# A change to a kernel

A Trainium2 kernel in raw Bass for eight cores. Each change is traced through the code before it is run; then its result is given, and at the end why.

## The inputs

From the reference program:

~~~python
kernel_name = 'mk_seq_preln_d1_jaxref_1024_35d2e1'
def setup_inputs(seed: int = 0):
    np.random.seed(seed)
    _w = jnp.asarray
    def _L0_attn_setup():
        import jax, jax.numpy as jnp
        import numpy as np
        EMBED = 1024
        N_HEAD = 16
        HEAD_DIM = EMBED // N_HEAD
        key = jax.random.key(seed)
        ks = jax.random.split(key, 9)
        def xavier(k, shape, fan_in, fan_out):
            bound = float(np.sqrt(6.0 / (fan_in + fan_out)))
            return jax.random.uniform(k, shape, jnp.float32, -bound, bound)
        x = jax.random.normal(ks[0], (4, 2048, EMBED), jnp.float32)
        wq = xavier(ks[1], (N_HEAD, EMBED, HEAD_DIM), EMBED, HEAD_DIM)
        wk = xavier(ks[2], (N_HEAD, EMBED, HEAD_DIM), EMBED, HEAD_DIM)
        wv = xavier(ks[3], (N_HEAD, EMBED, HEAD_DIM), EMBED, HEAD_DIM)
        bq = jnp.zeros((N_HEAD, 1, HEAD_DIM), jnp.float32)
        bk = jnp.zeros((N_HEAD, 1, HEAD_DIM), jnp.float32)
        bv = jnp.zeros((N_HEAD, 1, HEAD_DIM), jnp.float32)
        bnd = 1.0 / float(np.sqrt(EMBED))
        wo = jax.random.uniform(ks[4], (EMBED, EMBED), jnp.float32, -bnd, bnd)
        bo = jax.random.uniform(ks[5], (EMBED,), jnp.float32, -bnd, bnd)
        return {'x': x, 'wq': wq, 'bq': bq, 'wk': wk, 'bk': bk, 'wv': wv, 'bv': bv, 'wo': wo, 'bo': bo}
    _L0_attn_in = _L0_attn_setup()
    def _L0_ffn_setup():
        import jax, jax.numpy as jnp
        import numpy as np
        D_IN, D_HID = (1024, 4096)
        def _ternary(key, shape):
            return jax.random.randint(key, shape, -1, 2).astype(jnp.float32)
        def _tlin(x, w, s):
            return jnp.einsum('bsi,oi->bso', x, w) * s
        key = jax.random.key(seed)
        ks = jax.random.split(key, 12)
        inv = lambda fan: 1.0 / np.sqrt(fan).astype(np.float32)
        return {'x': jax.random.normal(ks[0], (4, 2048, D_IN), dtype=jnp.float32), 'w1_w': _ternary(ks[1], (D_HID, D_IN)), 'w1_s': jax.random.uniform(ks[2], (D_HID,), dtype=jnp.float32) * inv(D_IN), 'w2_w': _ternary(ks[3], (D_HID, D_IN)), 'w2_s': jax.random.uniform(ks[4], (D_HID,), dtype=jnp.float32) * inv(D_IN), 'h1_w': _ternary(ks[5], (D_HID, D_HID)), 'h1_s': jax.random.uniform(ks[6], (D_HID,), dtype=jnp.float32) * inv(D_HID), 'h2_w': _ternary(ks[7], (D_HID, D_HID)), 'h2_s': jax.random.uniform(ks[8], (D_HID,), dtype=jnp.float32) * inv(D_HID), 'w3_w': _ternary(ks[9], (D_IN, D_HID)), 'w3_s': jax.random.uniform(ks[10], (D_IN,), dtype=jnp.float32) * inv(D_HID)}
    _L0_ffn_in = _L0_ffn_setup()
    _d = {
        "L0_attn_x": _L0_attn_in["x"],
        "L0_attn_wq": _L0_attn_in["wq"],
        "L0_attn_bq": _L0_attn_in["bq"],
        "L0_attn_wk": _L0_attn_in["wk"],
        "L0_attn_bk": _L0_attn_in["bk"],
        "L0_attn_wv": _L0_attn_in["wv"],
        "L0_attn_bv": _L0_attn_in["bv"],
        "L0_attn_wo": _L0_attn_in["wo"],
        "L0_attn_bo": _L0_attn_in["bo"],
        "L0_ffn_w1_w": _L0_ffn_in["w1_w"],
        "L0_ffn_w1_s": _L0_ffn_in["w1_s"],
        "L0_ffn_w2_w": _L0_ffn_in["w2_w"],
        "L0_ffn_w2_s": _L0_ffn_in["w2_s"],
        "L0_ffn_h1_w": _L0_ffn_in["h1_w"],
        "L0_ffn_h1_s": _L0_ffn_in["h1_s"],
        "L0_ffn_h2_w": _L0_ffn_in["h2_w"],
        "L0_ffn_h2_s": _L0_ffn_in["h2_s"],
        "L0_ffn_w3_w": _L0_ffn_in["w3_w"],
        "L0_ffn_w3_s": _L0_ffn_in["w3_s"],
    }
    _x0 = _d["L0_attn_x"]
    _d["L0_attn_x"] = jax.random.normal(jax.random.fold_in(jax.random.key(seed), 1), (8, 2048, 1024), dtype=_x0.dtype)
    del _x0
    return _d
~~~

## The kernel

This version passes the check below. Parts that the changes do not touch are left out, as marked.

~~~python
import itertools
import numpy as np
from contextlib import ExitStack
import concourse.bass as bass
import concourse.mybir as mybir
from concourse.bass_utils import run_bass_kernel_spmd
F32 = mybir.dt.float32
BF16 = mybir.dt.bfloat16
AF = mybir.ActivationFunctionType
ALU = mybir.AluOpType
AX = mybir.AxisListType
B, S, D, H, E, HID = 8, 2048, 1024, 16, 64, 4096
KD = D // 128
KH = HID // 128
NPAIR = H // 2
TC = S // 128
QS = float(8.0 ** -0.5)
LN_EPS = 1e-5
THALF = S // 2
ARENA_SIZE = 211968
NBOTH = 5
UNITS = ([(j, h) for j in range(NBOTH) for h in range(2)] + [(j, 0) for j in range(NBOTH, 8)]
         + [(j, 1) for j in range(NBOTH, 8)])
# ... lines 24 to 26 left out
NPB = 8
KSTEP = 60
OSTART = 32 * (8 + NBOTH) + 12
OASTART = 380
VLAG = 4
VRUN = 4
TURN = 0.3
def side_items():
    out = []
    def window(a, b, *part):
        out.extend((x, a, b) for x in part)
    for j in range(1, 8):
        both = j <= NBOTH
        window(KSTEP * (j - 1), KSTEP * j - 4,
               *([("q", j - 1, 1)] if both else []), ("k", j, 0),
               *([("nq", j - 1, 1)] if both else []), ("k", j, 1), ("nk", j, 0), ("q", j, 0),
               ("nk", j, 1), *([("v", 2 * j - 2), ("v", 2 * j - 1)] if j <= 4 else []), ("nq", j, 0))
    window(7 * KSTEP, OSTART - 10, ("q", NBOTH, 1))
    for j in range(NBOTH, 7):
# ... lines 46 to 55 stand in the diff
    jobs, users, left, came = {}, {}, {}, {}
    def job(name, eng, us, after, prio, lag):
        jobs[name] = (eng, us, prio, lag)
        left[name] = len(after)
        came[name] = 0.0
        for a in after:
            users.setdefault(a, []).append(name)
    for c in range(TC):
        g = [i for i, (a, b) in enumerate(GROUPS) if a <= c < b][0]
        job(("x", c), "in", 0.0, [], 0, 0.0)
        job(("bn", c), "DVE", 1.6, [("x", c)], (2, c), 0.0)
        job(("nz", c), "ACT", 1.19, [("nw", g)] + ([("tr", c - 4)] if c >= 4 else []), (1, c), 0.1)
        job(("tr", c), "PE", 0.55, [("nz", c)] + ([("kt", c - 2)] if c >= 2 else []), (0, c), 0.2)
        job(("kt", c), "ACT", 0.97, [("tr", c)], (1, c), 0.1)
        job(("v", c), "PE", 1.74, [("kt", c), ("wv", 0)] + ([("kv", c - 2)] if c >= 2 else []), (3, c), 0.2)
# ... lines 71 to 76 left out
    for x, (w, blk) in enumerate((("k", 0), ("q", 0), ("k", 1), ("q", 1), ("k", 2), ("k", 3))):
        after = [("kt", 4 * blk + 3)] + ([("kq", x - 1 if x == 5 else x - 2)] if x >= 2 else [])
        job(("qk", x), "PE", 1.74, after, (0, 50 + x), 0.2)
# ... lines 80 to 91 left out
    while ("fm", 2) not in begun:
# ... lines 93 to 103 left out
        for e in ready:
            can = [n for n in ready[e] if n[1] == nextc.get(n[0], 0)]
            if can and busy[e] <= now + 1e-9:
# ... lines 107 to 112 left out
                for u in users.get(n, []):
# ... lines 114 to 122 left out
def pe_pick(ready, rank, val, now):
    best = None
    for n in ready:
        if n[0] == "S":
# ... lines 127 to 138 left out
def timetable(side, norms, late_values):
# ... lines 140 to 142 left out
    def job(name, eng, us, after, prio, lag=None):
        after = [a for a in after if a is not None]
        eng_of[name], took[name], left[name], rank[name] = eng, us, len(after), prio
        late[name] = {"PE": 0.27, "ACT": 0.08, "DVE": 0.1, "SP": 2.3}[eng] if lag is None else lag
        users.setdefault(name, [])
        for a in after:
# ... lines 149 to 152 left out
    for it in range(NS):
        I, c = divmod(it, TC)
        j, qb = BLOCKS[I]
        h = qb // 2
        after = [("E", it - 2) if it >= 2 else None]
        if it % 32 == 0 and (j or h):
            after += [("F", at[("q", j, h)])] + ([("F", at[("k", j, 1)])] if j and not h else [])
        job(("S", it), "PE", 0.216, after, (0, 0))
        after = [("S", it)] + ([("V", it - NPB, 0), ("V", it - NPB, 1)] if it >= NPB else [])
        if it % 32 == 0:
            after += [("M", x) for x in (norms.index(("nq", j, h)), norms.index(("nk", j, 1))) if x >= 3]
        job(("E", it), "ACT", 1.1, after, (1, it))
        after = [("E", it)] + ([("C", I - 1)] if c == 0 and I else [])
        if I == 0 and c in late_values:
            after += [("vk", c)]
        if c == 0 and j == 4 and h == 0:
            after += [("F", at[("v", 7)])]
        for o in range(2):
            job(("V", it, o), "PE", 0.216, after, (1, it + VLAG))
        if c == TC - 1 and I < NB - 1:
            job(("C", I), "DVE", 1.4, [("V", it, 0), ("V", it, 1), ("D", I - 2) if I >= 2 else None], (0, 0))
            job(("DR", I), "SP", 1.1, [("C", I), ("RC", I - 1) if I else None], (0, it), 4.5)
            job(("RC", I), "DVE", 0.25, [("DR", I)], (1, 0))
            job(("DB", I), "SP", 4.5, [("RC", I), ("D", I - 1) if I else None], (0, it), 6.5)
            job(("D", I), "DVE", 1.4, [("DB", I)], (2, 0))
    total, done = {}, {}
    for x, a, b in side:
        total[a] = total.get(a, 0) + 2 * rounds_of(x) + 6
    for x, (item, a, b) in enumerate(side):
        kind, nr = item[0], rounds_of(item)
        free = ("F", x - 1) if x else None
        want = done.get(a, 0)
        done[a] = want + 2 * nr + 6
        if kind == "l":
            job(("R", x, 0), "PE", 1.0, [free, ("ST", KD - 1)], (1, a))
            job(("F", x), "DVE", 2.2, [("R", x, 0)], (1, 0))
            job(("VA", item[1]), "DVE", 1.0, [("F", x)], (1, 0))
            continue
        for r in range(2 * nr):
            after = ([free] if x else [("vk", c) for c in late_values]) if r == 0 else [("R", x, r - 1)] if r == nr else []
            if kind in ("nk", "nq") and r == 0:
# ... lines 194 to 199 stand in the diff
        last = [("R", x, 2 * nr - 1)]
        if kind in ("q", "k"):
            n = norms.index(("n" + kind,) + item[1:])
            job(("F", x), "DVE", 1.3, last, (1, 0))
# ... lines 204 to 210 stand in the diff
            job(("F", x), "DVE", 1.3, last, (1, 0))
            job(("M", n), "DVE", 0.5, [("F", x)], (1, 0))
        else:
            m = item[1]
            job(("F", x), "DVE", 1.5, last + ([("ST", m - 1)] if m else []), (1, 0))
            job(("ST", m), "DVE", 4.2 if m else 2.8, [("F", x)], (3, 0))
            for y in (2 * m, 2 * m + 1):
                job(("X", y), "SP", 0.6, [("F", x)], (1, y), 4.0)
    for y in range(16):
        job(("A", y), "DVE", 1.4, [("RS", 0)], (4, y))
    job(("RT", 0), "ACT", 2.4, [("VA", 0), ("VA", 1)], (0, 0), 0.2)
    job(("RS", 0), "DVE", 4.8, [("RT", 0)], (1, 0))
    engines = ("PE", "ACT", "DVE", "SP")
    ready = {e: [] for e in engines}
# ... lines 225 to 232 left out
    while n_left:
        for t, n in [y for y in soon if y[0] <= now + 1e-9]:
            soon.remove((t, n))
            if n in gate:
                held.add(n)
# ... lines 238 to 240 left out
        for e in engines:
            while ready[e] and busy[e] <= now + 1e-9:
# ... lines 243 to 249 left out
                if pick[0] == "S":
# ... lines 251 to 281 left out
def build_nc():
    nc = bass.Bass("TRN2", target_bir_lowering=False)
    xst = nc.dram_tensor("xst", [128, KD * S], F32, kind="ExternalInput").ap()
    xtm_d = nc.dram_tensor("xtm", [TC, 128, D], F32, kind="ExternalInput").ap()
# ... lines 286 to 291 left out
    bv_d = nc.dram_tensor("bvr", [128, D], F32, kind="ExternalInput").ap()
    bo_d = nc.dram_tensor("bo", [128, 8], F32, kind="ExternalInput").ap()
    w1_d = nc.dram_tensor("w1", [KH, 128, KD * 128], F32, kind="ExternalInput").ap()
    w2_d = nc.dram_tensor("w2", [KH, 128, KD * 128], F32, kind="ExternalInput").ap()
    h1_d = nc.dram_tensor("h1", [KH, 128, KH * 128], F32, kind="ExternalInput").ap()
    h2_d = nc.dram_tensor("h2", [KH, 128, KH * 128], F32, kind="ExternalInput").ap()
    w3_d = nc.dram_tensor("w3", [KD, 128, KH * 128], F32, kind="ExternalInput").ap()
# ... lines 299 to 302 left out
    s3_d = nc.dram_tensor("s3", [128, KD], F32, kind="ExternalInput").ap()
    out_fm = nc.dram_tensor("out_fm", [128, KD * S], F32, kind="ExternalOutput").ap()
    x2hbm = nc.dram_tensor("x2hbm", [128, KD * S], F32, kind="Internal").ap()
    xn1d = nc.dram_tensor("xn1d", [128, KD * THALF], BF16, kind="Internal").ap()
# ... lines 307 to 311 left out
    bo_sb = nc.alloc_sbuf_tensor("bo_sb", [128, 8], F32)[:]
# ... lines 313 to 316 left out
    s3_sb = nc.alloc_sbuf_tensor("s3_sb", [128, KD], F32)[:]
# ... lines 318 to 321 left out
    q_sb = at("q_sb", 0, NPAIR * S, BF16)
    k_sb = at("k_sb", 32768, NPAIR * S, BF16)
    v_sb = at("v_sb", 65536, TC * NPAIR * 192, BF16)
    wv_sb = at("wv_sb", 114688, 8192, BF16)
    wo_sb = at("wo_sb", 114688, 8192, BF16)
# ... lines 327 to 380 left out
    with es:
        s_v = es.enter_context(nc.semaphore("s_v"))
# ... lines 383 to 390 left out
        idx_of = {it_: x for x, it_ in enumerate(items)}
        norms = [("nq", 0, 0), ("nk", 0, 0), ("nk", 0, 1)] + [x for x in items if x[0] in ("nq", "nk")]
        norm_no = {x: i for i, x in enumerate(norms)}
        pf_before = [sum(1 for y in items[:x] if y[0] != "o") for x in range(len(items) + 1)]
# ... lines 395 to 397 left out
        for p in itertools.chain(*steps["PE"]):
            if p[0] == "V":
                seen[p[1]] = seen.get(p[1], 0) + 1
# ... lines 401 to 426 left out
        def wkey(w, j, h):
            return ("q4", j) if w == "q" and h == 1 and NBOTH <= j <= 6 else (w, j)
# ... lines 429 to 436 left out
        def x2p(b, m):
            if b < 2:
                return x2a[b][:, m * 512:(m + 1) * 512]
            return x2b[2 * (b - 2) + m // 4][:, (m % 4) * 512:(m % 4 + 1) * 512]
        sem = {}
        for nm in ("x0", "x1", "x2", "x3", "x4", "x5", "x6", "x7", "bqk", "bv", "cst", "id", "on",
# ... lines 443 to 445 left out
                   "scx", "exp", "rnd", "ev", "pd", "ab", "pf", "da", "rc", "db", "dc", "ml",
                   "xr0", "xr1", "xr2", "xr3", "x2e", "st0", "st1", "va", "lnx", "rl", "xn0",
# ... lines 448 to 451 left out
        NP3 = KD // 2
# ... lines 453 to 488 left out
        def landed(p, name):
# ... lines 490 to 507 left out
        with nc.psum_tensor("ps_f", [128, 4096], F32) as ps_f:
# ... lines 509 to 514 left out
            def pbank(b):
                return ps_f[:, b * 512:(b + 1) * 512]
            with nc.Block() as blk:
                def xres_slot(x):
                    if x < 16:
                        return x2p(x % 2, x // 2), "xa", 16
                    if x < 24:
                        return xearly[:, (x - 16) * 512:(x - 15) * 512], "xe%d" % (x - 16), 1
                    if x < 28:
                        return xres[:, (x - 24) * 512:(x - 23) * 512], "xr%d" % (x - 24), 1
                    return xlast[:, (x - 28) * 512:(x - 27) * 512], "xl%d" % (x - 28), 1
                def xres_load(g, x):
                    b, m = (x % 2, x // 2) if x < 16 else (2 + (x - 16) // 8, x % 8)
                    dst, landed, _ = xres_slot(x)
                    g.dma_start(dst, xst[:, m * S + b * 512: m * S + (b + 1) * 512]
                                ).then_inc(sem[landed], 16)
                @blk.gpsimd
                def _(g):
# ... lines 533 to 553 left out
                    loads = []
                    for w, j, b in wloads[4:]:
# ... lines 556 to 559 left out
                        loads.append((done_at[u - 1] if u else -1, w, j, u, y))
                        content[b] = (w, j)
                    v_done = done_at[idx_of[("v", 7)]]
                    first_wo = min(I for I in sent_at if sent_at[I] >= v_done)
                    for p in range(8):
                        loads.append((sent_at[first_wo + p], "o", p, 0, first_wo + p))
                    for x in range(16):
                        y = 4 * 4 + x // 3
                        loads.append((sent_at[y], "x", x, 0, y))
                    loads.sort(key=lambda y: y[0])
                    for at_, w, j, u, y in loads:
                        if w == "o" and j == 0:
                            g.wait_ge(sem["pd"], idx_of[("v", 7)] + 1)
                            g.wait_ge(sem["vp"], TC)
                        elif u:
                            g.wait_ge(sem["pd"], u)
                        elif w == "x":
                            if j == 0:
                                g.wait_ge(sem["rnd"], 2 * TC * 16)
                        elif w != "o":
                            g.wait_ge(sem["qp"], 6)
                        if y is not None:
                            g.wait_ge(sem["dc"], 32 * (y + 1))
                        if w == "o":
                            g.dma_start(wo_sb[:, j * 1024:(j + 1) * 1024], wo_d[:, j * 1024:(j + 1) * 1024]
                                        ).then_inc(sem["wo"], 16)
                        elif w == "x":
                            xres_load(g, j)
                        else:
                            load_w(w, j)
# ... lines 590 to 596 stand in the diff
                    def load_x(c):
                        if c >= 8:
                            sy.wait_ge(sem["xt"], c - 7)
                        sy.dma_start(xin(c), xtm_d[c]).then_inc(sem["x%d" % (c % 8)], 16)
                    for c in range(3):
                        load_x(c)
                    for c in range(3, TC):
                        d = c - (3 if c < 6 else 4)
                        sy.wait_ge(sem["x%d" % (d % 8)], 16 * (d // 8 + 1))
                        load_x(c)
                        if c == 5:
                            sy.dma_start(bqs, bq_d).then_inc(sem["bqk"], 16)
                            sy.dma_start(bks, bk_d).then_inc(sem["bqk"], 16)
                        elif c == 9:
                            sy.dma_start(bvrep_sb, bv_d).then_inc(sem["bv"], 16)
                    for dst, src in ((ones_f, ones_c), (bo_sb, bo_d), (s1_sb, s1_d), (s2_sb, s2_d),
# ... lines 613 to 620 left out
                    def den_rep(I):
# ... lines 622 to 625 left out
                        if I >= 1:
                            sy.wait_ge(sem["ml"], 2 * I)
                        sy.dma_start(rb[0:64, :], dend[2 * I:2 * I + 1].partition_broadcast(64)
                                     ).then_inc(sem["dc"], 16)
                        sy.dma_start(rb[64:128, :], dend[2 * I + 1:2 * I + 2].partition_broadcast(64)
                                     ).then_inc(sem["dc"], 16)
                    def store_x2(m, b):
                        sy.wait_ge(sem["x2e"], 2 * m + b + 1)
                        sy.dma_start(x2hbm[:, m * S + b * 512: m * S + (b + 1) * 512],
                                     x2p(b, m)).then_inc(sem["st0"], 16)
# ... lines 636 to 645 left out
                    for x in range(16):
                        b, m = 2 + x // 8, x % 8
                        sy.wait_ge(sem["x2e"], 16 + x + 1)
                        sy.dma_start(x2hbm[:, m * S + b * 512: m * S + (b + 1) * 512],
                                     x2p(b, m)).then_inc(sem["st1"], 16)
                @blk.tensor
                def _(t):
                    def transposes(c):
# ... lines 654 to 659 left out
                        for k in range(KD):
# ... lines 661 to 665 left out
                    def first_qk(x):
# ... lines 667 to 673 left out
                        for k in range(KD):
                            ins = t.matmul(pbank(qk0_bank[x]),
# ... lines 676 to 678 left out
                                           start=(k == 0), stop=(k == KD - 1))
                        ins.then_inc(sem["qp"], 1)
                    def v_chunk(c):
# ... lines 682 to 686 left out
                        for k in range(KD):
                            ins = t.matmul(pbank(6 + c % 2),
# ... lines 689 to 691 left out
                                           start=(k == 0), stop=(k == KD - 1))
                        ins.then_inc(sem["vp"], 1)
                    def first_norm(x):
# ... lines 695 to 701 left out
                        for b in range(2):
                            ins = t.matmul(pbank(4 + b), ones_bf,
# ... lines 704 to 715 left out
                    def scores(it):
# ... lines 717 to 721 left out
                        elif it % 32 == 0:
                            need = [("q", j, qb // 2)] + ([("k", j, 1)] if j else [])
                            t.wait_ge(sem["pf"], max(pf_before[idx_of[y] + 1] for y in need))
# ... lines 725 to 727 left out
                        for hh in range(2):
                            p0 = hh * 64
                            ins = t.matmul(
                                pbank(2 * (it % 2) + hh),
                                k_sb[p0:p0 + 64, j * S + c * 128: j * S + (c + 1) * 128],
                                q_sb[p0:p0 + 64, j * S + qb * 512: j * S + (qb + 1) * 512],
# ... lines 734 to 736 left out
                    def values(a, o):
# ... lines 738 to 750 left out
                        if c == 0 and j == 4:
                            t.wait_ge(sem["vone"], 2)
                            t.wait_ge(sem["pf"], pf_before[idx_of[("v", 7)] + 1])
                        ins = None
                        for p0 in (0, 64):
                            hh = (p0 // 64) ^ o
                            v0 = vbase(c, j) + hh * 64
                            ins = t.matmul(
                                pbank(4 + hh), v_sb[p0:p0 + 64, v0:v0 + 128],
                                pbuf[p0:p0 + 64, (a % NPB) * 1024 + hh * 512:(a % NPB) * 1024 + (hh + 1) * 512],
# ... lines 761 to 763 left out
                    def banks_free(x):
                        if x == 0:
                            t.wait_ge(sem["vev"], TC)
                        elif items[x - 1][0] == "o":
                            t.wait_ge(sem["x2e"], 2 * items[x - 1][1] + 2)
                        else:
                            t.wait_ge(sem["pf"], pf_before[x])
                    def side_operands(item, u, p0, k):
                        kind = item[0]
                        if kind in ("q", "k"):
                            b, val = wbuf[wkey(*item)]
                            h = item[2]
                            return (wqk[p0:p0 + 64, b * 1024 + k * 128: b * 1024 + (k + 1) * 128],
                                    xnh[h][p0:p0 + 64, k * 1024 + u * 512: k * 1024 + (u + 1) * 512])
                        if kind == "v":
                            c = 2 * item[1] + u
# ... lines 780 to 785 stand in the diff
                            return (wo_sb[p0:p0 + 64, m * 1024 + k * 128: m * 1024 + (k + 1) * 128],
                                    q_sb[p0:p0 + 64, k * S + u * 512: k * S + (u + 1) * 512])
                        return (ones_bf[p0:p0 + 64, :],
                                q2buf[norm_no[item] % 2][p0:p0 + 64, u * 512:(u + 1) * 512])
                    def side_round(x, r):
                        item = items[x]
                        kind = item[0]
                        if kind == "l":
                            banks_free(x)
                            t.wait_ge(sem["acc1"], 2 * (item[1] + 1))
                            t.wait_ge(sem["cst"], 16 * 7)
                            t.matmul(pbank(6), ones_f, lnacc[0][:, item[1] * 1024: item[1] * 1024 + 512],
                                     start=True, stop=True)
                            t.matmul(pbank(7), ones_f, lnacc[0][:, item[1] * 1024 + 512: item[1] * 1024 + 1024],
                                     start=True, stop=True).then_inc(sem["pd"], 1)
                            return
                        nr = rounds_of(item)
                        if r == 0:
                            banks_free(x)
                            if kind in ("q", "k"):
                                b, val = wbuf[wkey(*item)]
                                t.wait_ge(sem["wb%d" % b], val)
                            elif kind == "v":
                                t.wait_ge(sem["wv1"], 16)
# ... lines 810 to 815 stand in the diff
                                t.wait_ge(sem["sq"], norm_no[item] + 1)
                        second = r >= nr
                        if r == nr:
                            t.wait_ge(sem["ab"], x + 1)
                        k = r % nr
                        ins = None
                        for p0 in (0, 64):
                            u = (p0 // 64) ^ (1 if second else 0)
                            lhs, rhs = side_operands(item, u, p0, k)
                            ins = t.matmul(pbank(6 + u), lhs, rhs, start=(k == 0 and not second),
                                           stop=(k == nr - 1 and second))
                        if r == nr - 1:
                            ins.then_inc(sem["ab"], 1)
                        elif r == 2 * nr - 1:
                            ins.then_inc(sem["pd"], 1)
# ... lines 831 to 840 left out
                def _(sc):
# ... lines 842 to 859 left out
                    def keep_qk(x):
# ... lines 861 to 863 left out
                        sc.activation((q_sb if w == "q" else k_sb)[:, blk_ * 512:(blk_ + 1) * 512],
                                      pbank(qk0_bank[x]), AF.Identity, scale=QS,
# ... lines 866 to 892 left out
                def unit_bank(x):
                    return x - 8 if 8 <= x < 12 else (6, 7, 4, 5)[x % 4]
# ... lines 895 to 907 left out
                def ln1_square(sc, x):
                    b, m = 2 + x // 8, x % 8
                    sc.wait_ge(sem["x2e"], 16 + x + 1)
# ... lines 911 to 914 left out
                    sc.activation(sqt[:, (x % 2) * 512:(x % 2 + 1) * 512], x2p(b, m), AF.Square
                                  ).then_inc(sem["sqa"], 1)
                def ln_mean_var(v, h, b, p0, p1, done_sem):
                    mb = lnm[h][:, b * 512:(b + 1) * 512]
                    vb = lnv[h][:, b * 512:(b + 1) * 512]
                    vop(v, "tensor_scalar_mul", mb, p0, 1.0 / D)
                    vop(v, "tensor_mul", vb, mb, mb)
                    v.wait_ge(s_v, n["v"])
                    v.scalar_tensor_tensor(vb, p1, 1.0 / D, vb, ALU.mult, ALU.subtract).then_inc(done_sem, 1)
                def ln_newton(v, h, ue, y):
                    vop(v, "tensor_mul", ue, ue, y)
                    vop(v, "tensor_mul", ue, ue, y)
                    vop(v, "tensor_scalar", ue, ue, -0.5, 1.5, ALU.mult, ALU.add)
                    vop(v, "tensor_mul", y, y, ue)
                def ln_apply(v, h, m, b, x, done_sem):
                    tmp = lntmp[h][:, (x % 2) * 512:(x % 2 + 1) * 512]
                    vop(v, "tensor_sub", tmp, x2p(2 * h + b, m), lnm[h][:, b * 512:(b + 1) * 512])
# ... lines 932 to 935 left out
                def _(v):
# ... lines 937 to 951 left out
                    def newton(g):
# ... lines 953 to 959 left out
                        v.tensor_scalar(nwt[:, r], nwt[:, r], -0.5, 1.5, ALU.mult, ALU.add
# ... lines 961 to 966 left out
                    def keep_v(c):
# ... lines 968 to 970 left out
                        v.tensor_add(v_out(c, 0),
                                     pbank(6 + c % 2).rearrange("p (j t e) -> p j t e", t=2, e=64),
                                     bvrep_sb[:, 0:512].rearrange("p (j t e) -> p j t e", t=2, e=64)
                                     ).then_inc(sem["vev"], 1)
                    def squares(y):
                        x = norm_no[y]
                        kind, j, h = y
                        if x >= 5:
                            v.wait_ge(sem["pd"], idx_of[norms[x - 2]] + 1)
                        elif x >= 2:
                            v.wait_ge(sem["n"], x - 1)
                        src = (q_sb if kind == "nq" else k_sb)[:, j * S + h * 1024: j * S + (h + 1) * 1024]
                        v.tensor_mul(q2buf[x % 2], src, src).then_inc(sem["sq"], 1)
                    def guard(y):
                        kind, j, h = y
                        x = norm_no[y]
                        if kind == "nk" and h == 1:
                            v.tensor_max(kmx[:, j:j + 1], nmx[:, norm_no[("nk", j, 0)]:norm_no[("nk", j, 0)] + 1],
                                         nmx[:, x:x + 1]).then_inc(sem["km"], 1)
                        for hq in range(2):
                            xq, xk = norm_no[("nq", j, hq)], norm_no[("nk", j, 1)]
                            if max(xq, xk) == x:
                                u = units.index((j, hq))
                                v.wait_ge(sem["km"], j + 1)
                                v.tensor_scalar(cneg[:, u:u + 1], nmx[:, xq:xq + 1], kmx[:, j:j + 1], -0.505,
                                                ALU.add, ALU.mult).then_inc(sem["cn"], 1)
# ... lines 997 to 1022 left out
                    def keep_block(I):
                        v.wait_ge(sem["rnd"], 2 * TC * (I + 1))
                        if I >= 2:
                            v.wait_ge(sem["ml"], 2 * (I - 1))
                        v.tensor_copy(sE[I % 2], pbank(4)).then_inc(sem["ev"], 1)
                        v.tensor_copy(sO[I % 2], pbank(5)).then_inc(sem["ev"], 1)
# ... lines 1029 to 1031 left out
                    def divide(I):
                        j, qb = blocks[I]
                        o = j * S + qb * 512
                        v.wait_ge(sem["dc"], 32 * (I + 1))
                        v.tensor_mul(q_sb[0:64, o:o + 512], sE[I % 2][0:64, :], rb[0:64, :]).then_inc(sem["ml"], 1)
                        v.tensor_mul(q_sb[64:128, o:o + 512], sO[I % 2][64:128, :], rb[64:128, :]).then_inc(sem["ml"], 1)
                    def finish(x):
                        item = items[x]
                        kind = item[0]
                        v.wait_ge(sem["pd"], x + 1)
                        if kind in ("q", "k"):
                            kind, j, h = item
                            dst, bias = (q_sb, bqs) if kind == "q" else (k_sb, bks)
                            o = j * S + h * 1024
                            v.tensor_scalar(dst[:, o:o + 1024], ps_f[:, 3072:4096], QS, bias[:, j:j + 1],
                                            ALU.mult, ALU.add).then_inc(sem["pf"], 1)
                        elif kind == "v":
                            ins = None
                            for u in range(2):
                                ins = v.tensor_add(
                                    v_out(2 * item[1] + u, 1),
                                    pbank(6 + u).rearrange("p (j t e) -> p j t e", t=2, e=64),
                                    bvrep_sb[:, 512:1024].rearrange("p (j t e) -> p j t e", t=2, e=64))
                            ins.then_inc(sem["pf"], 1)
                        elif kind == "oa":
                            m = item[1]
                            if m == 0:
                                v.wait_ge(sem["xa"], 16 * 16)
                            v.scalar_tensor_tensor(x2p(0, m), pbank(6), bo_sb[:, m:m + 1], x2p(0, m),
# ... lines 1061 to 1066 stand in the diff
                            for b in range(2):
                                v.tensor_add(x2p(b, m), pbank(6 + b), x2p(b, m)).then_inc(sem["x2e"], 1)
                        elif kind == "l":
                            ln_mean_var(v, 0, item[1], pbank(6), pbank(7), sem["pf"])
                        else:
                            v.reduce_max(nmx[:, norm_no[item]:norm_no[item] + 1], ps_f[:, 3072:4096], axis=AX.X
                                         ).then_inc(sem["pf"], 1)
                    def x2_sums(m):
                        for b in range(2):
                            v.wait_ge(sem["x2e"], 2 * m + b + 1)
                            sa = lnacc[0][:, b * 1024: b * 1024 + 512]
                            qa = lnacc[0][:, b * 1024 + 512: b * 1024 + 1024]
                            if m == 0:
                                vop(v, "tensor_copy", sa, x2p(b, m))
                                vop(v, "tensor_mul", qa, x2p(b, m), x2p(b, m))
                                continue
                            tmp = lnm[0][:, b * 512:(b + 1) * 512]
                            vop(v, "tensor_mul", tmp, x2p(b, m), x2p(b, m))
                            v.wait_ge(s_v, n["v"])
                            if m < KD - 1:
                                vop(v, "tensor_add", sa, sa, x2p(b, m))
                                vop(v, "tensor_add", qa, qa, tmp)
                            else:
                                v.tensor_add(sa, sa, x2p(b, m)).then_inc(sem["acc1"], 1)
                                v.tensor_add(qa, qa, tmp).then_inc(sem["acc1"], 1)
                    def apply0(y):
                        ln_apply(v, 0, y // 2, y % 2, y, sem["xn0"])
                    late = [y for it in range(NS - 4, NS) for kind, y in steps["DVE"][it] if kind == "A"]
                    v.wait_ge(sem["cst"], 16 * 7)
                    for it in range(NS):
                        for kind, y in steps["DVE"][it]:
                            if kind == "A" and y in late or kind == "D" and y == NB - 2:
# ... lines 1099 to 1105 left out
                            elif kind == "D":
# ... lines 1107 to 1109 left out
                            elif kind == "Q":
                                made = (norms[y][0][1],) + norms[y][1:]
                                v.wait_ge(sem["pf"], pf_before[idx_of[made] + 1])
                                squares(norms[y])
                            elif kind == "M":
                                v.wait_ge(sem["pf"], pf_before[idx_of[norms[y]] + 1])
# ... lines 1116 to 1118 left out
                            elif kind == "VA":
                                v.wait_ge(sem["pf"], pf_before[idx_of[("l", y)] + 1])
# ... lines 1121 to 1123 left out
                                v.tensor_scalar_add(vb, vb, LN_EPS).then_inc(sem["va"], 1)
                            elif kind == "RS":
                                v.wait_ge(sem["rl"], 1)
                                ln_newton(v, 0, lntmp2[0], lnv[0])
                            else:
                                apply0(y)
                    keep_block(NB - 1)
                    divide(NB - 2)
                    for y in late[:1]:
                        apply0(y)
                    recip(NB - 1)
                    for y in late[1:4]:
                        apply0(y)
                    def unit(x):
# ... lines 1138 to 1143 stand in the diff
                    rest = late[4:]
                    for x in range(16):
                        if x == 12:
                            v.wait_ge(sem["st0"], 16 * 16)
                        unit(x)
                        if x == 5:
                            divide(NB - 1)
                        elif x % 2 and rest:
                            apply0(rest.pop(0))
                    for y in rest:
                        apply0(y)
                def ln1_sums(t, b, pb):
                    t.wait_ge(sem["acc1"], 4 + 8 * (b + 1))
                    t.wait_ge(sem["sa1"], 8 * (b + 1))
                    t.matmul(pbank(pb), ones_f, lnacc[1][:, b * 1024: b * 1024 + 512],
                             start=True, stop=True)
                    t.matmul(pbank(pb + 1), ones_f, lnacc[1][:, b * 1024 + 512: b * 1024 + 1024],
# ... lines 1161 to 1174 stand in the diff
                    t.wait_ge(sem["ml"], 2 * (NB - 2))
                    for x in range(2):
                        project(x, 0, NPAIR - 1)
                    t.wait_ge(sem["exp"], NS)
                    for x in range(8, 12):
                        project(x, 0, NPAIR - 1)
                    t.wait_ge(sem["ml"], 2 * (NB - 1))
                    for x in range(2):
                        project(x, NPAIR - 1, NPAIR)
                    for x in range(2, 8):
                        if x == 2:
                            t.wait_ge(sem["ev"], 2 * NB)
                        elif x >= 4:
                            t.wait_ge(sem["x2e"], 16 + x - 3)
                        project(x, 0, NPAIR)
                    t.wait_ge(sem["ml"], 2 * NB)
                    for x in range(8, 12):
                        project(x, NPAIR - 1, NPAIR)
                    for x in range(12, 16):
                        t.wait_ge(sem["x2e"], 16 + x - 7)
                        project(x, 0, NPAIR)
                @blk.gpsimd
                def _(g):
# ... lines 1198 to 1233 left out
                    def unit_sum(x):
                        b, m = x // 8, x % 8
                        sa = lnacc[1][:, b * 1024: b * 1024 + 512]
                        g.wait_ge(sem["x2e"], 16 + x + 1)
                        if m >= 1:
                            g.wait_ge(sem["sa1"], x)
                            g.tensor_add(sa, sa, x2p(2 + b, m)).then_inc(sem["sa1"], 1)
                        else:
                            g.tensor_copy(sa, x2p(2 + b, m)).then_inc(sem["sa1"], 1)
                    for hf in range(2):
# ... lines 1244 to 1252 left out
                        if hf == 0:
# ... lines 1254 to 1256 left out
                            g.wait_ge(sem["ml"], 2 * (NB - 1))
                            g.wait_ge(sem["dc"], 32 * NB)
# ... lines 1259 to 1265 left out
                        for q in range(4, 4 * NP):
# ... lines 1267 to 1271 left out
                            elif 32 <= q < 40 and q % 2 == 0:
                                if q == 32 and hf == 0:
                                    g.wait_ge(sem["x2e"], 32)
# ... lines 1275 to 1283 left out
                def _(sy):
                    sy.wait_ge(sem["ln1"], 16)
                    sy.dma_start(xn1d, mats[8]).then_inc(sem["xsp"], 16)
                    for lay, hf, mi, fr, nxt, gb in stages:
# ... lines 1288 to 1305 left out
                        elif lay == "w3":
                            xo = fr[1]
                            pieces = (("12", 0, 1), ("21", 1, 0), ("22", 1, 1), ("11", 0, 0))
                            def load_x2(i, w, r, nn):
                                o = (i + r * NP3) * S + hf * 1024 + nn * 512
# ... lines 1311 to 1322 left out
                            for i in range(NP3):
                                for w, r, nn in pieces:
                                    sy.wait_ge(sem["b" + w], gb + i + 1)
                                    o = (i + r * NP3) * S + hf * 1024 + nn * 512
# ... lines 1327 to 1334 left out
                def _(t):
# ... lines 1336 to 1345 left out
                    for lay, hf, mi, fr, nxt, gb in stages:
                        if lay == "w12":
                            for q in range(2 * NP):
                                c = hf * 2 * NP + q
                                if hf == 0 and q == 0:
                                    t.wait_ge(sem["xn0"], 16)
                                    t.wait_ge(sem["x2e"], 16 + 12)
                                elif hf == 0 and q == 1:
                                    t.wait_ge(sem["x2e"], 32)
# ... lines 1355 to 1359 left out
                                for second in range(2):
# ... lines 1361 to 1371 left out
                                    for k in range(KD):
                                        for nn in range(2):
                                            ins = t.matmul(
# ... lines 1375 to 1377 left out
                                                start=(k == 0), stop=(k == KD - 1))
# ... lines 1379 to 1381 left out
                        lb = bound({"h2": "h1", "w3": "h2"}.get(lay), hf)
                        for i in range(np_):
# ... lines 1384 to 1411 left out
                            t.wait_ge(sem["top%d" % (g % 2)], landed(g, "top"))
# ... lines 1413 to 1416 left out
                            t.wait_ge(sem["bot%d" % (g % 2)], landed(g, "bot"))
# ... lines 1418 to 1431 left out
                def _(sc):
                    sc.wait_ge(sem["ml"], 2 * NB)
# ... lines 1434 to 1496 left out
                def _(v):
                    def wait_top(g):
                        v.wait_ge(sem["top%d" % (g % 2)], landed(g, "top"))
                    def wait_bot(g):
                        v.wait_ge(sem["bot%d" % (g % 2)], landed(g, "bot"))
# ... lines 1502 to 1521 left out
                    for lay, hf, mi, fr, nxt, gb in stages:
                        if lay == "w12":
                            for q in range(2 * NP):
# ... lines 1525 to 1532 left out
                                if hf == 0 and 2 <= q < 4:
                                    v.wait_ge(sem["l1"], q - 1)
                                    pb = 2 if q == 3 else 6
                                    ln_mean_var(v, 1, q - 2, pbank(pb), pbank(pb + 1), sem["l1r"])
# ... lines 1537 to 1588 left out
                        for i in range(np_):
# ... lines 1590 to 1612 left out
                            if lay == "w3":
# ... lines 1614 to 1618 left out
                                v.scalar_tensor_tensor(
                                    ostg[xo][:, 512:1024], bank(g, "Y"), s3_sb[:, i:i + 1],
                                    x2r[xo][:, 512:1024], ALU.mult, ALU.add).then_inc(sem["b12"], 1)
# ... lines 1622 to 1625 left out
                                v.scalar_tensor_tensor(
                                    ostg[xo][:, 1024:1536], bank(g, "Z"),
                                    s3_sb[:, i + NP3:i + NP3 + 1],
                                    x2r[xo][:, 1024:1536], ALU.mult, ALU.add).then_inc(sem["b21"], 1)
# ... lines 1630 to 1646 left out
                            if lay == "w3":
# ... lines 1648 to 1651 left out
                                v.scalar_tensor_tensor(
                                    ostg[xo][:, 1536:2048], c2buf, s3_sb[:, i + NP3:i + NP3 + 1],
                                    x2r[xo][:, 1536:2048], ALU.mult, ALU.add).then_inc(sem["b22"], 1)
# ... lines 1655 to 1664 left out
                            if lay == "w3":
# ... lines 1666 to 1669 left out
                                v.scalar_tensor_tensor(
                                    ostg[xo][:, 0:512], c1buf, s3_sb[:, i:i + 1],
                                    x2r[xo][:, 0:512], ALU.mult, ALU.add).then_inc(sem["b11"], 1)
# ... lines 1673 to 1687 left out
def kernel(**inputs):
    ins = inputs
# ... lines 1690 to 1696 left out
    wq_m = np.asarray(ins["L0_attn_wq"], np.float32).transpose(1, 0, 2).reshape(D, D)
    wk_m = np.asarray(ins["L0_attn_wk"], np.float32).transpose(1, 0, 2).reshape(D, D)
    wv_m = np.asarray(ins["L0_attn_wv"], np.float32).transpose(1, 0, 2).reshape(D, D)
    wq_st = np.ascontiguousarray(
        wq_m.reshape(KD, 128, NPAIR, 128).transpose(1, 2, 0, 3).reshape(128, 8192))
    wk_st = np.ascontiguousarray(
        wk_m.reshape(KD, 128, NPAIR, 128).transpose(1, 2, 0, 3).reshape(128, 8192))
    wv_st = np.ascontiguousarray(
        wv_m.reshape(KD, 128, D).transpose(1, 0, 2).reshape(128, 8192))
    woT = np.ascontiguousarray(np.asarray(ins["L0_attn_wo"], np.float32).T)
    wo_st = np.ascontiguousarray(
        woT.reshape(KD, 128, KD, 128).transpose(1, 2, 0, 3).reshape(128, 8192))
    bq_st = np.ascontiguousarray(
        np.asarray(ins["L0_attn_bq"], np.float32).reshape(NPAIR, 2, 64)
        .transpose(1, 2, 0).reshape(128, NPAIR))
    bk_st = np.ascontiguousarray(
        np.asarray(ins["L0_attn_bk"], np.float32).reshape(NPAIR, 2, 64)
        .transpose(1, 2, 0).reshape(128, NPAIR))
    bv_st = np.ascontiguousarray(
        np.broadcast_to(np.asarray(ins["L0_attn_bv"], np.float32).reshape(1, D), (128, D)))
    bo_st = np.ascontiguousarray(np.asarray(ins["L0_attn_bo"], np.float32).reshape(KD, 128).T)
# ... lines 1718 to 1726 left out
    s3_st = np.ascontiguousarray(np.asarray(ins["L0_ffn_w3_s"], np.float32).reshape(KD, 128).T)
    nc = build_nc()
    in_maps = []
    for c in range(B):
        xc = np.ascontiguousarray(
            x[c].T.reshape(KD, 128, S).transpose(1, 0, 2).reshape(128, KD * S))
        in_maps.append({
            "xst": xc, "xtm": np.ascontiguousarray(x[c]).reshape(TC, 128, D), "wq": wq_st, "wk": wk_st, "wv": wv_st, "wo": wo_st,
# ... lines 1735 to 1738 left out
    res = run_bass_kernel_spmd(nc, in_maps, core_ids=list(range(B)))
    outs = []
    for c in range(B):
        o = np.asarray(res.results[c]["out_fm"], np.float32)
        outs.append(o.reshape(128, KD, S).transpose(1, 0, 2).reshape(D, S).T)
    return np.ascontiguousarray(np.stack(outs, 0))
~~~

## The check

Each version is built for the chip and then run in the instruction-level simulator with its race detector on. The run must end, and the outputs must be finite and agree with the reference within bounds. A version can fail by a data race, a semaphore race, a deadlock, NaN or inf, wrong values, a read of memory that it has not written, or a refusal by the build. The simulator fills memory that was never written with NaN and refuses most reads of bytes that still belong to an earlier tile.

## Change 1, to the kernel above

~~~diff
--- before.py
+++ after.py
@@ -46,10 +46,11 @@
         window(7 * KSTEP, OSTART - 10, ("q", j + 1, 1), ("nq", j, 1))
     window(7 * KSTEP, OSTART - 10, ("nq", 7, 1))
     window(OASTART, OSTART - 10, *[("oa", m) for m in range(KD)])
+    window(OSTART - 10, OSTART + 12, *[("ob", m) for m in range(0, KD, 2)])
     window(OSTART, OSTART + 40, *[("o", m) for m in range(KD)], ("l", 0), ("l", 1))
     return out
 def rounds_of(item):
-    return {"nk": 1, "nq": 1, "oa": NBOTH, "o": NPAIR - NBOTH}.get(item[0], KD)
+    return {"nk": 1, "nq": 1, "oa": NBOTH, "ob": NBOTH, "o": NPAIR - NBOTH}.get(item[0], KD)
 GROUPS = tuple((a, a + 2) for a in range(0, TC, 2))
 LANDS = (5, 9, 11.5, 13.2, 15.5, 18, 20.5, 22.5, 25, 27, 29, 31, 33, 36, 39, 42, 44)
 def input_order():
@@ -194,6 +195,8 @@
                 after += [("Q", norms.index(item))]
             if kind == "oa" and r == 0:
                 after += [("D", 4 * NBOTH - 3)]
+            if kind == "ob" and r == 0:
+                after += [("D", 4 * NBOTH - 1)]
             if kind == "o" and r == 0:
                 after += [("D", 2 * (8 + NBOTH) - 1)]
             job(("R", x, r), "PE", 0.216, after, (1, a + (b - a) * (want + r + 3) / total[a]))
@@ -204,7 +207,7 @@
             job(("Q", n), "DVE", 0.75, [("F", x)] + ([("R", at[norms[n - 2]], 1)] if n >= 5 else []), (2, 0))
         elif kind == "v":
             job(("F", x), "DVE", 1.4, last, (1, 0))
-        elif kind == "oa":
+        elif kind in ("oa", "ob"):
             job(("F", x), "DVE", 1.5, last, (1, 0))
         elif kind in ("nq", "nk"):
             n = norms.index(item)
@@ -590,7 +593,7 @@
                     g.wait_ge(sem["pd"], idx_of[("q", 7, 1)] + 1)
                     for x in range(16, 32):
                         if x % 2 == 0:
-                            g.wait_ge(sem["dc"], 32 * (23 + (x - 16) // 2 - 1))
+                            g.wait_ge(sem["dc"], 32 * (22 + (x - 16) // 4 if x < 24 else 23 + (x - 16) // 2 - 1))
                         xres_load(g, x)
                 @blk.sync
                 def _(sy):
@@ -780,6 +783,10 @@
                             return (xnh[c // 8][p0:p0 + 64, k * 1024 + (c % 8) * 128:
                                                 k * 1024 + (c % 8 + 1) * 128],
                                     wv_sb[p0:p0 + 64, k * 1024 + 512: k * 1024 + 1024])
+                        if kind == "ob":
+                            m = item[1] + u
+                            return (wo_sb[p0:p0 + 64, m * 1024 + k * 128: m * 1024 + (k + 1) * 128],
+                                    q_sb[p0:p0 + 64, k * S + 1024: k * S + 1536])
                         if kind in ("oa", "o"):
                             m = item[1]
                             k += NBOTH if kind == "o" else 0
@@ -810,6 +817,8 @@
                             elif kind == "oa":
                                 t.wait_ge(sem["wo"], 16 * 8)
                                 t.wait_ge(sem["ml"], 2 * (4 * NBOTH - 2))
+                            elif kind == "ob":
+                                t.wait_ge(sem["ml"], 2 * 4 * NBOTH)
                             elif kind == "o":
                                 t.wait_ge(sem["ml"], 4 * (8 + NBOTH))
                             else:
@@ -1061,6 +1070,15 @@
                                                    ALU.add, ALU.add)
                             v.scalar_tensor_tensor(x2p(1, m), pbank(7), bo_sb[:, m:m + 1], x2p(1, m),
                                                    ALU.add, ALU.add).then_inc(sem["pf"], 1)
+                        elif kind == "ob":
+                            ins = None
+                            for u in range(2):
+                                m = item[1] + u
+                                res, landed, loads = xres_slot(16 + m)
+                                v.wait_ge(sem[landed], 16 * loads)
+                                ins = v.scalar_tensor_tensor(res, pbank(6 + u), bo_sb[:, m:m + 1], res,
+                                                             ALU.add, ALU.add)
+                            ins.then_inc(sem["pf"], 1)
                         elif kind == "o":
                             m = item[1]
                             v.wait_ge(sem["pf"], pf_before[idx_of[("oa", m)] + 1])
@@ -1138,6 +1156,10 @@
                         b, m = 2 + x // 8, x % 8
                         res, landed, loads = xres_slot(16 + x)
                         v.wait_ge(sem["wp"], x + 1)
+                        if x < 8:
+                            v.wait_ge(sem["pf"], pf_before[idx_of[("ob", m - m % 2)] + 1])
+                            v.tensor_add(x2p(b, m), pbank(unit_bank(x)), res).then_inc(sem["x2e"], 1)
+                            return
                         v.wait_ge(sem[landed], 16 * loads)
                         v.scalar_tensor_tensor(x2p(b, m), pbank(unit_bank(x)), bo_sb[:, m:m + 1], res,
                                                ALU.add, ALU.add).then_inc(sem["x2e"], 1)
@@ -1161,14 +1183,17 @@
                              start=True, stop=True).then_inc(sem["l1"], 1)
                 @blk.tensor
                 def _(t):
+                    def first_pair(x):
+                        return NBOTH if x < 8 else 0
                     def project(x, j0, j1):
                         b, m = 2 + x // 8, x % 8
                         ins = None
+                        j0 = max(j0, first_pair(x))
                         for j in range(j0, j1):
                             ins = t.matmul(pbank(unit_bank(x)),
                                            wo_sb[:, m * 1024 + j * 128: m * 1024 + (j + 1) * 128],
                                            q_sb[:, j * S + b * 512: j * S + (b + 1) * 512],
-                                           start=(j == 0), stop=(j == NPAIR - 1))
+                                           start=(j == first_pair(x)), stop=(j == NPAIR - 1))
                         if j1 == NPAIR:
                             ins.then_inc(sem["wp"], 1)
                     t.wait_ge(sem["pf"], pf_before[len(items)])
~~~

### Trace

1. The diff, hunk by hunk.
- `side_items`: four items `("ob", m)`, m = 0, 2, 4, 6, window 418 to 440, before the `o` items. `rounds_of` gives 5.
- `timetable`: the first round of `ob` depends on `("D", 19)`; its `F` is a 1.5 us DVE job.
- gpsimd: the `dc` thresholds for x = 18..23 are lower.
- `side_operands`: `ob` reads `wo_sb` row block m = item + u, and `q_sb` columns k*S+1024..1536.
- `side_round`: `ob` waits `ml` >= 40.
- `finish`: `ob` adds banks 6 and 7 and `bo_sb` into `xearly` in place, then one `pf` increment.
- `unit`: for x < 8, a `pf` wait and a two-input add.
- `project`: for x < 8, pairs 5..7 only, with start at j = 5.

2. Arithmetic split. `UNITS` begins with (0,0),(0,1)..(4,1): ten units of two blocks, so blocks 0..19 cover j < 5 and all four qb. The columns k*S+1024..1536 are qb = 2; for j = 4 that is block 18. `divide` increments `ml` twice, so block 18 needs 38; `2 * 4 * NBOTH` = 40 covers it. The passing `oa` constant 36 covers blocks 0..17, that is qb 0 and 1 of j = 4, which agrees. `project` with b = 2 reads columns b*512 = 1024, the same quarter. Pairs 0..4 come from `ob`, 5..7 from `project`: eight in all, each once.

3. Rounds of `ob`, nr = 5. r = 0: p0 = 0 gives u = 0, bank 6, start; p0 = 64 gives u = 1, bank 7, start. r = 4: the last matmul increments `ab`. r = 5: waits `ab` >= x+1, then p0 = 0 goes to bank 7 and p0 = 64 to bank 6, no start. r = 9: stop, `pd` incremented. Do two row tiles write one bank at the same time? The Trainium skill's PSUM page says this raises a collision; here bank 6 receives rows 0:64 only in the first half and rows 64:128 only after the `ab` wait. Bank 6 ends with m = item, bank 7 with m = item + 1, both over all 128 contraction rows. Every item before `ob` contributes one `ab`, so x+1 is exact.

4. Counters. `pf_before` counts every item other than `o`, so `ob` adds one each, and `finish` gives one `pf`, on the second of its two instructions. The Trainium skill describes VectorE's queue as strict FIFO, so that increment also follows the bank 6 read in issue; its completion on the same engine is needed for both banks. The next item's `banks_free` waits `pf_before[x]`; for the first `o`, items[x-1] is `("ob", 6)`, so the `pf` branch is taken, not the `x2e` branch. `pd` also grows by one per item, so the `x + 1` waits remain aligned. The first `project` waits `pf_before[len(items)]`, which includes the four.

5. Operands of `ob` in `finish`. `xres_slot(16 + m)` for m = 0..7 gives x = 16..23, all in `xearly`, with semaphores `xe0`..`xe7` and one load. Slots are 512 fp32 each, disjoint. m = item + u for item 0,2,4,6 covers 0..7. Each slot is waited at 16 before the add. One PSUM input and one SBUF tensor are legal for VectorE, as is fp32 output in SBUF. `bo_sb` follows the `cst` wait at the head of the DVE loop. `wo_sb` is covered by the wait 16*8 in the earlier `oa` items on the same PE queue.

6. `unit` for x < 8. Without the landed wait, could `res` still be the raw load? The `pf` wait is for `("ob", m - m % 2)`: m = 0 and 1 map to item 0, m = 7 to item 6. The increment sits on the later of the two adds, so m odd is itself signalled; m even is the add before, separated by one DVE operation and much later work. The skill's VectorE page warns that a same-engine read after write needs a semaphore; the wait supplies one. The bias is in `res` already, so the plain add omits it correctly. `wp` still rises by one per unit, since `j1 == NPAIR` holds in the last call of each.

7. `project` calls. x = 0, 1: first call j 5..6 with start at 5; second j 7 with stop. x = 2..7: j 5, 6, 7. x = 8..15: `first_pair` is 0, as before. No empty range occurs, so `ins` is never None when incremented.

8. Earlier loads. x = 16, 18 wait 32*22; x = 20, 22 wait 32*23; x = 24 gives 23 + 4 - 1 = 26, as before. Only x = 18..23 move: formerly 23, 24 and 25. Is `xearly` still in use by something those later `dc` values protected? Its allocation is in left-out lines. The load is behind `pd` >= idx of ("q", 7, 1) + 1, which ends all use of `xnh` and the projection weights. Blocks 22 to 24 only finish units (6,0) and begin (7,0); nothing visible is freed by them in 2 KiB pieces. The thresholds look like pacing; the alias itself cannot be confirmed.

9. Could DVE block? `finish(ob 0)` waits for `xe0`, `xe1`, whose loads need `dc` 32*22, so `recip(21)`; item 4 needs `recip(22)`. If the DVE order put `F` of `ob` ahead of those, a cycle would result. The `oa` chain comes first, and its m = 0 already waits `xa` 16*16, whose last load (x = 15, y = 21) needs `dc` 32*22. So recip(21) precedes `oa` 0 in any order that passes. For recip(22): eight `oa` items must finish in between, each 10 rounds at 0.216 plus 1.5 us and lags, about 4 us, together about 29 iterations. Block 22 ends only 16 iterations after block 21, and `RC` is chained behind a DMA of a few microseconds. With `OASTART` at 380, block 22 ends at 368, well earlier. The gate code is left out, but the margin holds on these figures.

10. Other orders. gpsimd passes the `pd` wait for ("q",7,1) before the `oa` items in the chain, so no reverse dependency on `ob`. Added load: 40 PE rounds and four DVE adds, while the final `project` loses 40 matmuls. `o` and `l` shift slightly; `late` is computed from the timetable, so a moved `A` is still executed either in the loop or after it. Later users of `xearly` were ordered behind the units' `x2e`, and the last access there is still the unit's read.

11. Weighing. The sum is split exactly, and every counter moves by what its waits expect. The riskiest new access is the in-place DVE write to `xearly`, closed by `v.wait_ge(sem[landed], 16 * loads)` before it and the `pf` wait before the unit's read. Remaining doubt rests on the unseen alias of `xearly` and the unseen gate of the timetable. The forecast is a pass.

Verdict before the run: it passes the check (chance of passing: 83 in 100).

### Result

The version failed with a data race.

~~~text
RaceCondition: Single-core race (core 0)
READ(x2a0_66) without proper synchronization with prior op WRITE(x2b3_71) which is DVE instruction #548, but this READ is only synchronized with DVE instructions through #546.
Prior Instruction I-10895 : DVE TensorScalarPtr out=[dt.float32@x2b3_71_set+1024:[[2048, 128], [1, 512]]] in=[dt.float32@ps_f_set+2048:[[4096, 128], [1, 512]], dt.float32@bo_sb_set+6:[[8, 128], [1, 1]], dt.float32@xlast_63_set+1024:[[2048, 128], [1, 512]]] op0=AluOpType.add reverse0=False op1=AluOpType.add reverse1=False apply_transpose=False is_tensor_scalar_addr=False is_scalar_tensor_tensor=True is_tensor_tensor_scan=False negate_second_output=False  update:S[a_x2e]++1
Current Instruction I-10900 : DVE TensorTensor out=[dt.float32@lnacc0_72_set+1024:[[2048, 128], [1, 512]]] in=[dt.float32@x2a0_66_set+3072:[[4096, 128], [1, 512]], dt.float32@lnm0_74_set:[[1024, 128], [1, 512]]] op=AluOpType.subtract  update:S[s_v]++1
~~~

## Trying a fix

The message's WRITE, DVE #548 with `xlast` offset 1024, is `unit(14)`: b = 3, m = 6, third slot of `x2b3`. The READ at `x2a0` offset 3072 is the first subtraction of `apply0(12)`. The two tiles therefore share bytes, and x2 block 0 is overwritten before its normalisation reads it, so a semaphore between them would keep wrong data. The loop pops `rest` after x = 1, 3, 7, 9, 11, 13, 15. The added `ob` window and its jobs likely moved more `A` jobs into `late`, leaving y = 12 for the pop after unit 15 and y = 14 for later. By the offsets, unit x from 12 on destroys the input of y = 2 * x - 16. A repair must apply up to that y before each such unit. The unit loop can enforce this whatever the timetable gives.

~~~diff
--- before.py
+++ after.py
@@ -1168,4 +1168,6 @@
                         if x == 12:
                             v.wait_ge(sem["st0"], 16 * 16)
+                        while x >= 12 and rest and rest[0] <= 2 * x - 16:
+                            apply0(rest.pop(0))
                         unit(x)
                         if x == 5:
~~~

With y = 10 popped after unit 11 and y = 11 after unit 13, the new loop applies 12 before unit 14, and 13 and 14 before unit 15. Each subtraction is followed by a step that likely waits on `s_v`, so its read is closed before the overwrite. No count changes. The risks are an output of the earlier applications that overlaps bytes still in use, their layout being left out, and a later fault hidden so far. A pass is likelier. Chance of passing: 80 in 100.

The patched version passed the check.

The run confirms that applying each block 0 slice before its unit cures the fault with all of change 1 kept; the patched version was not run on a chip. "must apply up to that y" is too strong: odd y reads block 1, so only even ones have this deadline, and `apply0(13)` goes early through list order. The part played by the `ob` jobs and the `s_v` step in `ln_apply` were guesses at left-out lines.

## Why change 1 failed

A buffer may be reused only after its last reader. Here `late[:4]` go before the units, and the pops come after x = 1, 3, 7, 9, 11 and 13, so at most ten late applies precede `unit(15)`. If `late` is the ascending tail up to y = 15, it may hold at most 11 jobs for `apply0(14)` to be in time. The failing order implies 14. The loop is unchanged from the passing kernel, so only the timetable's shorter `late` protected it. A chip would give wrong values too, since by the code's own order layer norm would read another block's result.

The trace in hindsight. Step 10 fell short at "a moved `A` is still executed either in the loop or after it". The sentence is true, but it does not make the move safe: execution was checked, its deadline was not. The same step counts "four DVE adds", but each of the four `ob` items issues two, so there are eight. Step 11's forecast of a pass falls with step 10.

The printed code pointed to the deadline. At x == 12, `v.wait_ge(sem["st0"], 16 * 16)` makes the unit wait for the stores that `store_x2` makes from `x2p(b, m)`, likely those of blocks 0 and 1. A unit writing block 3 needs that only if its destination reuses such buffers, and `ln_apply` reads the same `x2p(2 * h + b, m)`, so it needs the same protection. Counting pops gives five before x = 12, while `("l", 0), ("l", 1)` now queue behind forty more PE rounds.

Steps 2, 3, 5 and 7 hold. Step 8's doubt about `xearly` was not where the failure lay.

To carry over. When added work delays jobs that a computed timetable spills into a tail, count how many spill and check that each spilled read still comes before the write that reuses its buffer; a wait for stores before a write is a sign of such reuse.
